# A change to a kernel

A Trainium2 kernel in raw Bass. Each change is traced through the code before it is run; then its result is given, and at the end why.

## The inputs

From the reference program:

~~~python
kernel_name = 'mk_seq_preln_d2_jaxref_r4_fa5cc8'
~~~

The reference program's inputs, by name, type and shape:

~~~text
L0_attn_hidden_states: float32 [16, 512, 256]
L0_attn_w_q: float32 [256, 256]
L0_attn_w_k: float32 [256, 256]
L0_attn_w_v: float32 [256, 256]
L0_attn_w_o: float32 [256, 256]
L0_ffn_fast_b: float32 [16, 16]
L0_ffn_w_fc: float32 [1024, 256]
L0_ffn_w_proj: float32 [256, 1024]
L0_ffn_u: float32 [1024, 16]
L0_ffn_v: float32 [16, 256]
L0_ffn_gate: float32 []
L1_attn_qkv_w: float32 [768, 256]
L1_attn_qkv_b: float32 [768]
L1_attn_out_w: float32 [256, 256]
L1_attn_out_b: float32 [256]
L1_ffn_W_in: float32 [2040, 256]
L1_ffn_b_in: float32 [2040]
L1_ffn_W_out: float32 [256, 2040]
~~~

## The kernel

This version passes the check below. Parts that the changes do not touch are left out, as marked.

~~~python
import concourse.bass as bass
from concourse import mybir
from contextlib import ExitStack
import numpy as np
F32 = mybir.dt.float32
F16 = mybir.dt.float16
ACT = mybir.ActivationFunctionType
ALU = mybir.AluOpType
AX = mybir.AxisListType
P = 128
B, S, D = 16, 512, 256
T = S // P
KD = D // P
# ... lines 14 to 20 left out
F0 = 1024
M0 = F0 // P
PAR, DEPTH = 8, 7
NODES = 2 ** (DEPTH + 1) - 1
INNER = 2 ** DEPTH - 1
LEAVES = NODES - INNER
EPS = 1e-5
RANK = 16
HI, LO = 0, 1
QPART = [HI, HI, LO]
KPART = [HI, LO, HI]
# ... lines 32 to 35 left out
NMR = 3 * (S // BLK)
# ... lines 37 to 46 left out
def build(nc, t, out):
    ctx = ExitStack()
    with ctx:
        def sb(name, shape, dt=F32):
            return ctx.enter_context(nc.sbuf_tensor(name, shape, dt))
        def sem(name):
            return ctx.enter_context(nc.semaphore(name))
        x = [sb(f"x{q}", [P, T, D]) for q in range(PAIR)]
        h = sb("h", [P, T, D])
        hT = [sb(f"hT{i}", [P, 2, KD, S], F16) for i in range(PAIR)]
# ... lines 57 to 60 left out
        wfc = sb("wfc", [P, 2, KD, F0], F16)
        wpt = sb("wpt", [P, M0, D], F16)
        sclb = sb("sclb", [P, 2, D])
        win = sb("win", [P, 2, KD, PAR, NODES], F16)
# ... lines 65 to 70 left out
        anc = sb("anc", [INNER, NODES], F16)
        thr = sb("thr", [P, 2])
        idf = sb("idf", [P, P])
        idb = sb("idb", [P, P], F16)
        gate = sb("gate", [P, 1])
        qst = sb("qst", [P, PAIR, H // 2, S], F16)
        kst = sb("kst", [P, PAIR, H // 2, S], F16)
        qk = sb("qk", [P, 2, S])
        parts = sb("parts", [P, 2, 4, S], F16)
        vn = sb("vn", [P, 2, T, H, 2 * HD])
        probs = sb("probs", [P, 2, T, G, S])
        oT = sb("oT", [P, NG + 1, S])
# ... lines 83 to 86 left out
        nrow = sb("nrow", [ROWS, 2, S], F16)
# ... lines 88 to 112 left out
        raw_fc = flat(0, 4).rearrange("p (k n) -> p k n", k=KD)
        raw_pr = flat(4, 8).rearrange("p (k n) -> p k n", k=M0)
        raw_attn = flat(8, 16).rearrange("p (w k n) -> p w k n", w=8, k=KD)
        raw_in = flat(16, 24)[:, 0:KD * PAR * NODES].rearrange("p (k n) -> p k n", k=KD)
        raw_out = flat(24, 32).rearrange("p (a l e) -> p a l e", a=PAR, l=2)
        qst32 = qst[:, 1].rearrange("p a s -> p (a s)").bitcast(F32)
        hT32 = hT[1][:].rearrange("p c k s -> p (c k s)").bitcast(F32)
        wout32 = wout[:].rearrange("p c a l e -> p (c a l e)").bitcast(F32)
        wfc32 = wfc[:].rearrange("p c k n -> p (c k n)").bitcast(F32)
        oT32 = oT[:].rearrange("p a s -> p (a s)")
        wabs, tgt = wout32[:, 0:M0 * D], wout32[:, M0 * D:2 * M0 * D]
        tlt, nhl = qst32, hT32
        scl, hlf = oT32[:, 0:F0], oT32[:, F0:2 * F0]
        fbs, vs = oT32[0:RANK, 2 * F0:2 * F0 + RANK], oT32[0:RANK, 2 * F0 + RANK:2 * F0 + RANK + D]
        uTs, g1 = wfc32[0:RANK, 0:F0], wfc32[0:RANK, F0:2 * F0]
        onesf, onesp = sclb[:, 0, 0:P], sclb[:, 1, 0:P]
# ... lines 129 to 136 stand in the diff
        tern = sem("tern")
        g1_ps = sem("g1_ps")
        g1_sb = sem("g1_sb")
        low_ps = sem("low_ps")
        ones_set = sem("ones_set")
        pool_set = sem("pool_set")
        vn_set = sem("vn_set")
        w_hi = sem("w_hi")
        w_lo = sem("w_lo")
        w_lo_pool = sem("w_lo_pool")
        w_scaled = sem("w_scaled")
        krows_in = sem("krows_in")
        x_in = [sem(f"x_in{q}") for q in range(PAIR)]
# ... lines 150 to 187 left out
        sq = sem("sq")
        sq_hi = sem("sq_hi")
        sq_lo = sem("sq_lo")
        lg_ps = sem("lg_ps")
        lg_act = sem("lg_act")
        dec_sb = sem("dec_sb")
        sel_ps = sem("sel_ps")
        masked_sb = sem("masked_sb")
        mhi_sb = sem("mhi_sb")
        mlo_sb = sem("mlo_sb")
        y_out = [sem(f"y_out{q}") for q in range(PAIR)]
        block = ctx.enter_context(nc.Block())
        by_k = "(k p) n -> p k n"
# ... lines 201 to 213 stand in the diff
            (raw_in, *(win[:, p].rearrange("p k a n -> p k (a n)") for p in (HI, LO))),
            (raw_out[0:INNER, :, 0, :], wout[0:INNER, HI, :, 0, :], wout[0:INNER, LO, :, 0, :]),
            (raw_out[0:LEAVES, :, 1, :], wout[0:LEAVES, HI, :, 1, :], wout[0:LEAVES, LO, :, 1, :]),
        ]
        OWN, FC = 3, 8
        POOLED = len(w_parts) - OWN - 1
        TERN = 18
        NORM = {0: 0, 1: 1, 2: 2, 4: 3, 3: 4, 5: 5, 6: 6, 7: 7}
        DONE = {0: 0, 2: 1, 1: 2, 3: 3, 4: 4, 5: 5, 6: 6, 7: 7}
        T_BANK = {0: (7, 6), 1: (7, 6), 2: (1, 7), 3: (6, 7), 4: (0, 1), 5: (6, 7), 6: (1, 7), 7: (7, 6)}
        Q_BANK = {0: (6, 7, 6, 7), 1: (6, 7, 7, 7), 4: (0, 1, 6, 7), 5: (7, 7, 7, 7)}
        V_BANK = {0: (6, 7), 1: (7, 7), 4: (0, 1), 5: (7, 7)}
        N_BANK = {0: (7, 7, 7, 7), 1: (7, 0, 1, 7), 4: (7, 7, 7, 7), 5: (7, 6, 7, 6)}
        A_BANK = {0: (7, 0), 1: (0, 1), 4: (7, 0), 5: (7, 6)}
        P_BANK = {0: (1, 0), 1: (7, 6), 4: (1, 0), 5: (7, 6)}
        FFN = {2: 0, 3: 1, 6: 2, 7: 3}
        NFFN = len(FFN)
        def group_at(ph, g):
            return NG if ph % 2 and g == 0 else g
        def nat_h(ph):
            return h2 if ph == 1 else h[:]
        row_bank = bank[7].bitcast(F16)[0:ROWS]
        def sel_at(a, leaf):
            return bank[leaf if a < TREES - 4 else 6 + leaf]
        @block.sync
        def _(sp):
            def load(q, wrap):
                sp.dma_start(x[q][:], t["x"][bass.ds(wrap * PAIR + q, 1)].rearrange("o (t p) d -> p (o t) d", p=P)).then_inc(x_in[q], 16)
# ... lines 242 to 252 stand in the diff
                    sp.wait_ge((qk_hi, qk_lo)[part], n * 4 + (c + 1))
                    for s in range(SLOTS):
                        if slots[s] == part:
                            for half in range(2):
                                sp.dma_start(dst[half * HALF + s * HD:half * HALF + (s + 1) * HD, ai % 2, hf * G:(hf + 1) * G, :],
                                             parts[half * HALF:(half + 1) * HALF, part, c, :]).then_inc(stack[hf], 16)
            def rows_up(n, ai, g):
                sp.wait_ge(mrow_sb, n * NG + (g + 1))
                for half in range(2):
                    sp.dma_start(qst[half * HALF + MROW:half * HALF + KROWS, ai % 2, 2 * g:2 * g + 2, :],
                                 nrow[half * (ROWS // 2):(half + 1) * (ROWS // 2), g % 2, :]).then_inc(mstack[g % 2], 16)
            def send(b, q):
                sp.wait_ge(x_upd, (b * PHASES + 6 + q) * 2 + 2)
                sp.dma_start(out[bass.ds(b * PAIR + q, 1)].rearrange("o (t p) d -> p (o t) d", p=P),
                             xs[q].rearrange("p a (b d) -> p (a b) d", b=2)).then_inc(y_out[q], 16)
            def replace(b, q):
                sp.wait_ge(ln_h, b * (PHASES * T) + (7 + q) * T)
                sp.dma_start(xs[q], halves(q)).then_inc(x_kept[q], 16)
                sp.wait_ge(x_kept[q], b * 16 + 16)
                if b + 1 < PAIRS:
                    load(q, b + 1)
            for c in range(4):
# ... lines 275 to 285 stand in the diff
                    n = b * NATT + ai
                    if ai % 2 == 0:
                        rows_up(n, ai, 1)
                        stack_up(n + 1, ai + 1, 0)
                        stack_up(n + 1, ai + 1, 1)
                        rows_up(n, ai, 2)
                        rows_up(n, ai, 3)
                        stack_up(n + 1, ai + 1, 2)
                        stack_up(n + 1, ai + 1, 3)
                        rows_up(n + 1, ai + 1, 0)
                    else:
                        for g in range(1, NG):
# ... lines 298 to 302 left out
                sp.wait_ge(pv_step, b * (NATT * H) + NATT * H)
# ... lines 304 to 315 left out
            for q in range(PAIR):
                sp.wait_ge(y_out[q], 16 * PAIRS)
            for q in range(PAIR):
                sp.wait_ge(x_in[q], 16 * PAIRS)
                sp.wait_ge(stack[q], (16 * 4 * SLOTS) * (PAIRS * NATT))
            sp.wait_ge(mstack[0], 64 * PAIRS * NATT)
        @block.gpsimd
        def _(pool):
# ... lines 324 to 327 left out
            def weights_low(i):
                raw, hi, lo = w_parts[i]
                pool.wait_ge(w_hi, i + 1)
                pool.wait_ge(w_scaled, i - OWN + (i < FC))
                nc.gpsimd.tensor_tensor(lo, raw, hi, ALU.subtract).then_inc(w_lo_pool, 1)
            def rstd_of(b, ph):
                pool.wait_ge(ln_mv, (b * PHASES + NORM[ph]) * 7 + 7)
                nc.gpsimd.tensor_tensor(rstd[:], vpe[:], mhalf[:], ALU.pow).then_inc(ln_rstd, 1)
            def qk_low(n, c):
                pool.wait_ge(qk_sb, n * 4 + (c + 1))
                nc.gpsimd.tensor_tensor(parts[:, LO, c, :], qk[:, c % 2, :], parts[:, HI, c, :], ALU.subtract).then_inc(qk_lo, 1)
# ... lines 339 to 363 left out
            def attention_even(b, ph):
                n, l = b * NATT + ATT[ph], ph // 4
                if l:
                    rstd_of(b, 5)
                split_maxima(n, l, 1)
                qk_low(n + 1, 0)
                split_maxima(n, l, 2)
                qk_low(n + 1, 1)
# ... lines 372 to 374 left out
                qk_low(n + 1, 2)
                split_maxima(n + 1, l, 0)
                qk_low(n + 1, 3)
            def attention_odd(b, ph):
                n, l = b * NATT + ATT[ph], ph // 4
                split_maxima(n, l, 1)
                split_maxima(n, l, 2)
                split_maxima(n, l, 3)
                if l:
                    add_bias(b, 1)
                rstd_of(b, ph + 1)
            def leaf_low(b, a):
                for leaf, rows in ((0, INNER), (1, LEAVES)):
                    pool.wait_ge(mhi_sb, b * (2 * TREES) + (2 * a + leaf + 1))
# ... lines 389 to 400 stand in the diff
                more = b + 1 < PAIRS
                attention_even(b, 0)
                attention_odd(b, 1)
                for c in range(M0):
                    square(b, c)
                ffn_residual(b, 0)
                rstd_of(b, 4)
                rstd_of(b, 3)
                n2 = b * NATT + 2
                for c in range(4):
                    qk_low(n2, c)
                square(b, 8)
                square(b, 9)
# ... lines 414 to 425 left out
                for a in range(TREES):
                    if a == 5:
                        rstd_of(b, 7)
                    if more and a == 6:
                        rstd_of(b + 1, 0)
                    if more and a == 9:
                        qk_low(n4, 0)
                        qk_low(n4, 1)
                    if more and a == 10:
                        rstd_of(b + 1, 1)
                    if more and a == 11:
                        qk_low(n4, 2)
                        qk_low(n4, 3)
# ... lines 439 to 442 left out
        def _(act):
            def weights_high(i):
                nc.scalar.activation(w_parts[i][1], w_parts[i][0], ACT.Copy, scale=WS).then_inc(w_hi, 1)
                if i >= OWN and i != FC:
                    nc.scalar.activation(w_parts[i][0], w_parts[i][0], ACT.Copy, scale=WS).then_inc(w_scaled, 1)
            def hT_high(b, ph, k):
                act.wait_ge(hT_ps, (b * PHASES + NORM[ph]) * KD + (k + 1))
                nc.scalar.activation(hT[ph % 2][:, HI, k, :], bank[T_BANK[ph][k]], ACT.Copy).then_inc(hT_hi, 1)
            def qk_read(n, ph, c):
# ... lines 452 to 455 left out
                src = bank[Q_BANK[ph][c]]
                nc.scalar.activation(parts[:, HI, c, :], src, ACT.Identity, scale=scale, bias=bias).then_inc(qk_hi, 1)
                if c >= 2:
                    act.wait_ge(qk_lo, n * 4 + (c - 1))
                nc.scalar.activation(qk[:, c % 2, :], src, ACT.Identity, scale=scale, bias=bias).then_inc(qk_sb, 1)
            def values(n, ph, j):
                act.wait_ge(v_ps, n * 2 + (j + 1))
                nc.scalar.activation(vn[:, ph % 2, 2 * j:2 * j + 2, :, 0:HD].rearrange("p t a d -> p (t a) d"),
                                     bank[V_BANK[ph][j]].rearrange("p (a d) -> p a d", d=HD), ACT.Copy, scale=1.0 / WS).then_inc(v_sb, 1)
            def row_read(n, g):
# ... lines 466 to 468 left out
                nc.scalar.activation(nrow[:, g % 2, :], row_bank[:, 0:S], ACT.Copy).then_inc(mrow_sb, 1)
            def out_read(n, ph, g):
                act.wait_ge(pv_step, n * H + (g + 1) * T)
                nc.scalar.activation(oT[:, group_at(ph, g), :], bank[6], ACT.Copy).then_inc(oT_sb, 1)
            def attn_high(n, ph, k):
                act.wait_ge(aT_ps, n * KD + (k + 1))
                nc.scalar.activation(hT[ph % 2][:, HI, k, :], bank[A_BANK[ph][k]], ACT.Copy).then_inc(aT_hi, 1)
            def exps(b, ph, s, hf):
                n, g = b * NATT + ATT[ph], s // G
                act.wait_ge(exp_ps, n * (2 * H) + (2 * s + hf + 1))
                if b == 0 and ph == 0 and s == 4 and hf == 0:
                    act.wait_ge(w_lo_pool, POOLED)
# ... lines 481 to 520 left out
                    if s == 14:
                        hT_high(b, nxt, 0)
                        hT_high(b, nxt, 1)
            def relu(b, c):
                act.wait_ge(fc_ps, b * UNITS + (c + 1))
                if c >= 4:
                    act.wait_ge(sq, b * UNITS + (c - 3))
                nc.scalar.activation(rr[:, c % 4, :], bank[2 + c % 2], ACT.Relu, scale=1.0 / WS).then_inc(relu_rd, 1)
            def square_high(b, c):
                act.wait_ge(sq, b * UNITS + (c + 1))
                nc.scalar.activation(rhi[:, c % M0, :], r2[:, c % 4, :], ACT.Copy).then_inc(sq_hi, 1)
            act.wait_ge(first_in, 16 * len(first_loads))
            for i in range(OWN):
# ... lines 534 to 539 stand in the diff
            values(0, 0, 0)
            values(0, 0, 1)
# ... lines 542 to 548 stand in the diff
            nc.scalar.activation(g1, ps[0:RANK, 0:2, :].rearrange("p a s -> p (a s)"), ACT.Copy).then_inc(g1_sb, 1)
# ... lines 550 to 560 stand in the diff
                more = b + 1 < PAIRS
                attention_even(b, 0)
                attention_odd(b, 1)
                n1 = b * NATT + 1
                relu(b, 0)
                relu(b, 1)
                square_high(b, 0)
                relu(b, 2)
                square_high(b, 1)
                out_read(n1, 1, NG - 1)
                for c in range(3, M0):
                    relu(b, c)
                    square_high(b, c - 1)
                square_high(b, M0 - 1)
                attn_high(n1, 1, 0)
# ... lines 576 to 596 left out
                for a in range(TREES):
                    for leaf, rows in ((1, LEAVES), (0, INNER)):
# ... lines 599 to 604 left out
                        nc.scalar.activation(actv[0:rows, a % 2, leaf, :], bank[2 + leaf][0:rows], ACT.Silu, scale=1.0 / WS,
# ... lines 606 to 626 left out
                    for leaf, rows in ((0, INNER), (1, LEAVES)):
# ... lines 628 to 632 left out
        def _(dve):
            def stats_of(q, tt):
                nc.vector.bn_stats(stats[:, tt, :], x[q][:, tt, :]).then_inc(ln_stats, 1)
            def arrived(b, q):
                dve.wait_ge(x_in[q], b * 16 + 16)
                for tt in range(T):
                    stats_of(q, tt)
            def moments(b, ph):
                m = b * PHASES + NORM[ph]
                even, odd = stats[:, :, 0:3], stats[:, :, 3:6]
                dve.wait_ge(ln_stats, m * T + T)
                nc.vector.tensor_tensor(mean[:], even[:, :, 1], odd[:, :, 1], ALU.add).then_inc(ln_mv, 1)
                nc.vector.tensor_tensor(dif[:], even[:, :, 1], odd[:, :, 1], ALU.subtract).then_inc(ln_mv, 1)
                nc.vector.tensor_tensor(vpe[:], even[:, :, 2], odd[:, :, 2], ALU.add).then_inc(ln_mv, 1)
                dve.wait_ge(ln_mv, m * 7 + 3)
                nc.vector.tensor_scalar(mean[:], mean[:], 0.5, None, ALU.mult).then_inc(ln_mv, 1)
                nc.vector.tensor_tensor(dif[:], dif[:], dif[:], ALU.mult).then_inc(ln_mv, 1)
                nc.vector.tensor_scalar(vpe[:], vpe[:], 1.0 / D, EPS, ALU.mult, ALU.add).then_inc(ln_mv, 1)
                dve.wait_ge(ln_mv, m * 7 + 6)
                nc.vector.scalar_tensor_tensor(vpe[:], dif[:], 0.25, vpe[:], ALU.mult, ALU.add).then_inc(ln_mv, 1)
            def normalise(b, ph):
                dve.wait_ge(ln_rstd, b * PHASES + (NORM[ph] + 1))
                for tt in range(T):
                    nc.vector.tensor_scalar(h[:, tt, :], x[ph % 2][:, tt, :], mean[:, tt:tt + 1], rstd[:, tt:tt + 1],
                                            ALU.subtract, ALU.mult).then_inc(ln_h, 1)
            def hT_low(b, ph, k):
                dve.wait_ge(hT_hi, (b * PHASES + NORM[ph]) * KD + (k + 1))
                nc.vector.tensor_tensor(hT[ph % 2][:, LO, k, :], bank[T_BANK[ph][k]], hT[ph % 2][:, HI, k, :], ALU.subtract).then_inc(hT_lo, 1)
            def values(n, ph, j):
                dve.wait_ge(v_ps, n * 2 + (j + 1))
                nc.vector.scalar_tensor_tensor(
                    vn[:, ph % 2, 2 * j:2 * j + 2, :, 0:HD],
                    bank[V_BANK[ph][j]].rearrange("p (t a d) -> p t a d", t=2, d=HD), 1.0 / WS,
                    bv[:].rearrange("p (o a d) -> p o a d", o=1, d=HD).to_broadcast([P, 2, H, HD]), ALU.mult, ALU.add).then_inc(v_sb, 1)
            def maxima(n, l, e, tts):
                u, half, slot = e // G % 2, e % 2, e % G // 2
                for tt in tts:
                    dve.wait_ge(max_ps, n * (H * T) + (T * e + tt + 1))
                    if l == 0:
                        nc.vector.tensor_reduce(nmax[:, u, 2 * tt + half, :, slot], bank[tt % 2].rearrange("p (a s) -> p a s", s=BLK),
                                                AX.X, ALU.max, negate=True).then_inc(max_rd, 1)
                    else:
                        nc.vector.tensor_reduce(nmax[:, u, 2 * tt + half, 0, slot:slot + 1], bank[tt % 2],
                                                AX.X, ALU.max, negate=True).then_inc(max_rd, 1)
            def natural(n, ph, tt):
                nat = bank[N_BANK[ph][tt]].rearrange("p (a c) -> p a c", c=2 * HD)
# ... lines 679 to 684 left out
            def attn_low(n, ph, k):
                dve.wait_ge(aT_hi, n * KD + (k + 1))
                nc.vector.tensor_tensor(hT[ph % 2][:, LO, k, :], bank[A_BANK[ph][k]], hT[ph % 2][:, HI, k, :], ALU.subtract).then_inc(aT_lo, 1)
            def attn_residual(b, ph, half):
# ... lines 689 to 692 left out
                nc.vector.scalar_tensor_tensor(halves(q)[:, half, :], bank[P_BANK[ph][half]], 1.0 / WS, halves(q)[:, half, :],
# ... lines 694 to 699 left out
            def ffn_scale(b, q):
                for half in range(2):
                    dve.wait_ge(acc_ps, (b * NFFN + q) * 2 + (half + 1))
                    nc.vector.tensor_tensor(scaled[:, half, :], bank[4 + half], sclb[:].rearrange("p a d -> p (a d)"), ALU.mult).then_inc(scl_mul, 1)
            def tree_residual(b, q):
                dve.wait_ge(x_kept[q], b * 16 + 16)
                for half in range(2):
                    dve.wait_ge(acc_ps, (b * NFFN + 2 + q) * 2 + (half + 1))
                    nc.vector.scalar_tensor_tensor(xs[q][:, half, :], bank[4 + half], 1.0 / WS, xs[q][:, half, :],
# ... lines 709 to 712 left out
            def attention_even(b, ph):
                n, l, nxt = b * NATT + ATT[ph], ph // 4, ph + 1
                for s in range(H):
# ... lines 716 to 720 left out
                    if s == 1 and l:
                        normalise(b, 5)
# ... lines 723 to 731 left out
                    if s == 0 and l:
                        moments(b, 5)
            def attention_odd(b, ph):
                n, l, nxt = b * NATT + ATT[ph], ph // 4, ph + 1
                for s in range(H):
# ... lines 737 to 747 left out
                    if s == 12:
                        moments(b, nxt)
                        normalise(b, nxt)
# ... lines 751 to 757 left out
            def tern_fc():
                dve.wait_ge(mean_ps, 2)
# ... lines 760 to 764 left out
                nc.vector.tensor_tensor(v3(tgt, KD, F0), raw_fc, bc(hlf, KD, F0), ALU.is_gt).then_inc(tern, 1)
                nc.vector.tensor_tensor(v3(tlt, KD, F0), raw_fc, bc(nhl, KD, F0), ALU.is_lt).then_inc(tern, 1)
                dve.wait_ge(tern, 5)
                nc.vector.tensor_tensor(v3(tgt, KD, F0), v3(tgt, KD, F0), v3(tlt, KD, F0), ALU.subtract).then_inc(tern, 1)
                dve.wait_ge(tern, 6)
                nc.vector.tensor_tensor(v3(tgt, KD, F0), v3(tgt, KD, F0), raw_fc, ALU.subtract).then_inc(tern, 1)
                dve.wait_ge(tern, 7)
                nc.vector.tensor_tensor(raw_fc, raw_fc, v3(tgt, KD, F0), ALU.add).then_inc(tern, 1)
                dve.wait_ge(tern, 8)
                nc.vector.tensor_tensor(raw_fc, raw_fc, bc(scl, KD, F0), ALU.mult).then_inc(tern, 1)
            def tern_pr():
                dve.wait_ge(mean_ps, 3)
                for i in range(2):
                    nc.vector.tensor_scalar_max(sclb[:, i, :], bank[4][:, 0:D], 1e-5).then_inc(tern, 1)
# ... lines 779 to 787 left out
                for k in range(KD):
                    dve.wait_ge(low_ps, 2 * (k + 1))
                    nc.vector.scalar_tensor_tensor(
                        raw_fc[:, k, :], ps[:, [2, 6][k]:[2, 6][k] + 2, :].rearrange("p a s -> p (a s)"), gate[:, 0:1],
                        raw_fc[:, k, :], ALU.mult, ALU.add).then_inc(tern, 1)
                dve.wait_ge(tern, TERN)
            def weights_low(i):
                raw, hi, lo = w_parts[i]
                dve.wait_ge(w_hi, i + 1)
                nc.vector.scalar_tensor_tensor(lo, raw, WS, hi, ALU.mult, ALU.subtract).then_inc(w_lo, 1)
            nc.vector.memset(onesf, 1.0 / D).then_inc(ones_set, 1)
            nc.vector.memset(onesp, 1.0 / F0).then_inc(ones_set, 1)
            arrived(0, 0)
            moments(0, 0)
            normalise(0, 0)
            for i in range(OWN):
# ... lines 804 to 809 stand in the diff
            tern_pr()
            weights_low(FC)
            for e in range(4, LEAD):
                maxima(0, 0, e, range(T))
# ... lines 814 to 822 stand in the diff
                attention_odd(b, 1)
                n1 = b * NATT + 1
                square_low(b, 0)
                square_low(b, 1)
                for tt in range(3):
                    natural(n1, 1, tt)
                square_low(b, 2)
                natural(n1, 1, 3)
                for c in range(3, M0):
                    square_low(b, c)
                ffn_scale(b, 0)
                attn_low(n1, 1, 0)
# ... lines 835 to 837 left out
                moments(b, 4)
                attn_residual(b, 1, 0)
                attn_residual(b, 1, 1)
                normalise(b, 4)
# ... lines 842 to 845 left out
                moments(b, 3)
                normalise(b, 3)
# ... lines 848 to 863 left out
                for a in range(TREES):
# ... lines 865 to 867 left out
                    nc.vector.tensor_scalar(dec[0:INNER, a % 2, :], bank[2][0:INNER], binw[0:INNER, a % PAR, 0:1], 0.0,
# ... lines 869 to 880 left out
                    if a == 5:
                        moments(b, 7)
                        normalise(b, 7)
# ... lines 884 to 886 left out
                    if more and a == 6:
                        arrived(b + 1, 0)
                        moments(b + 1, 0)
                    if more and a == 7:
                        normalise(b + 1, 0)
# ... lines 892 to 896 left out
                    if more and a == 10:
                        arrived(b + 1, 1)
                        moments(b + 1, 1)
# ... lines 900 to 904 left out
                    for leaf, rows in ((0, INNER), (1, LEAVES)):
# ... lines 906 to 912 left out
                    if more and a == 10:
                        normalise(b + 1, 1)
# ... lines 915 to 923 left out
        def _(pe):
            mm = nc.tensor.matmul
            PRODUCTS = ((HI, HI), (LO, HI), (HI, LO))
            def by_weight(out_ps, w, col, width, src, arrive=None):
                for k in range(KD):
                    if arrive:
                        arrive(k)
                    for i, (a, c) in enumerate(PRODUCTS):
                        ins = mm(out_ps, w[:, a, k, col:col + width], src[:, c, k, :], start=k + i == 0, stop=k == KD - 1 and i == 2)
                return ins
            def by_token(out_ps, w, tt, src):
                for k in range(KD):
                    for i, (a, c) in enumerate(PRODUCTS):
                        ins = mm(out_ps, src[:, c, k, tt * P:(tt + 1) * P], w[:, a, k, :], start=k + i == 0, stop=k == KD - 1 and i == 2)
                return ins
            def transposed(b, ph, k):
                m = b * PHASES + NORM[ph]
                pe.wait_ge(ln_h, m * T + T)
                for tt in range(T):
                    i = nc.tensor.transpose(bank[T_BANK[ph][k]][:, tt * P:(tt + 1) * P], h[:, tt, k * P:(k + 1) * P], idf[:])
# ... lines 944 to 947 left out
            def qk_unit(n, ph, c, part=None):
                l, out_ps = ph // 4, bank[Q_BANK[ph][c]]
                for k in range(KD):
                    if part in (None, k):
                        for i, (a, d) in enumerate(PRODUCTS):
                            ins = mm(out_ps, (wq, wk)[c % 2][l][:, a, k, c // 2 * P:c // 2 * P + P], hT[ph % 2][:, d, k, :],
# ... lines 954 to 956 left out
            def v_unit(n, ph, j, part=None):
                l = ph // 4
                for i in range(2):
                    if part in (None, i):
                        ins = by_token(bank[V_BANK[ph][j]][:, i * D:(i + 1) * D], wv[l], 2 * j + i, hT[ph % 2])
                if part in (None, 1):
                    ins.then_inc(v_ps, 1)
            def maxima(n, ai, e, tt, first=True):
# ... lines 965 to 970 left out
                mm(bank[tt % 2], qst[lo:hi, ai % 2, e // 2, tt * P:(tt + 1) * P], kst[lo:hi, ai % 2, e // 2, :],
                   start=True, stop=True).then_inc(max_ps, 1)
            def maxima_rows(n, g):
                pe.wait_ge(msplit, n * (4 * NG) + 4 * (g + 1))
                for tt in range(T):
                    i = nc.tensor.transpose(row_bank[:, tt * P:(tt + 1) * P], npart[:, g % 2, tt, :], idb[:])
                i.then_inc(mrow_ps, 1)
            def scores(n, ai, s, kt):
                lo, hi = s % 2 * HALF, s % 2 * HALF + KROWS
                i = mm(bank[2 + kt], kst[lo:hi, ai % 2, s // 2, kt * P:(kt + 1) * P], qst[lo:hi, ai % 2, s // 2, :], start=True, stop=True)
                if kt % 2:
                    i.then_inc(exp_ps, 1)
            def weighted(n, ai, g, kt, halves=(0, 1)):
# ... lines 984 to 989 left out
                lo, hi = halves[0] * (S // 2), (halves[-1] + 1) * (S // 2)
                for j in range(G):
                    i = mm(bank[6][32 * j:32 * j + 32, lo:hi], vn[:, ai % 2, kt, G * g + j, :], probs[:, g % 2, kt, j, lo:hi],
                           start=kt == 0 and 0 in halves, stop=kt == T - 1 and 1 in halves, skip_group_check=True)
                if 1 in halves:
                    i.then_inc(pv_step, 1)
            def natural(n, ph, tt):
                for g in range(NG):
                    i = nc.tensor.transpose(bank[N_BANK[ph][tt]][:, g * P:(g + 1) * P], oT[:, group_at(ph, g), tt * P:(tt + 1) * P], idf[:])
                i.then_inc(nat_ps, 1)
            def attn_T(n, ph, k):
                for tt in range(T):
                    i = nc.tensor.transpose(bank[A_BANK[ph][k]][:, tt * P:(tt + 1) * P], nat_h(ph)[:, tt, k * P:(k + 1) * P], idf[:])
                i.then_inc(aT_ps, 1)
            def projected(n, ph, half):
# ... lines 1005 to 1010 stand in the diff
                        maxima(*ahead, kt)
                    if kt % 2 == 0:
                        if s == 0:
                            if ph % 2:
                                pe.wait_ge(exp_rd, n * (2 * H) + (hf - 1))
                            if ph == 4 and hf:
                                pe.wait_ge(scl_mul, b * (2 * PAIR) + 2 * PAIR)
                        else:
                            pe.wait_ge(exp_rd, n * (2 * H) + (2 * s + hf - 1))
                    scores(n, ATT[ph], s, kt)
            def attention_even(b, ph):
                ai, nxt = ATT[ph], ph + 1
                n = b * NATT + ai
                for s in range(H):
                    ahead = (n, ai, s + LEAD) if s + LEAD < H else (n + 1, ai + 1, s + LEAD - H)
                    if s % G == 0:
                        g = s // G
                        pe.wait_ge(mstack[g % 2], n * (2 * 32) + 32 * (g // 2 + 1))
                    pair_of_tiles(b, ph, n, ahead, s, 0)
                    split = s in ((4, 5, 9, 13, 14) if nxt == 1 else (5, 9, 13, 14))
                    if s == G and nxt == 1:
# ... lines 1032 to 1038 stand in the diff
                        transposed(b, nxt, 0)
                        transposed(b, nxt, 1)
                    if s == 1 and nxt == 1:
                        hT_read(b, nxt, 0)
                        maxima_rows(n, 1)
                    if s == 2 and nxt == 1:
                        hT_read(b, nxt, 1)
                        qk_unit(n + 1, nxt, 0)
                    if s == 3 and nxt == 1:
                        pe.wait_ge(mrow_sb, n * NG + 2)
                        qk_unit(n + 1, nxt, 1)
                    if s == 1 and nxt == 5:
                        maxima_rows(n, 1)
# ... lines 1052 to 1138 left out
            def hidden(b, c):
# ... lines 1140 to 1145 left out
                by_weight(bank[2 + c % 2], wfc, c % M0 * P, P, hT[c // M0], arrive).then_inc(fc_ps, 1)
            def project(b, c):
                k = c % M0
                pe.wait_ge(sq_lo, b * UNITS + (c + 1))
                for tt in range(T):
                    for part in (rhi, rlo):
                        i = mm(bank[4 + tt // 2][:, tt % 2 * D:(tt % 2 + 1) * D], part[:, k, tt * P:(tt + 1) * P], wpt[:, k, :],
# ... lines 1153 to 1155 left out
            def logits(b, a):
                if a >= 1:
                    pe.wait_ge(lg_act, b * (2 * TREES) + 2 * a)
                for leaf, rows in ((0, INNER), (1, LEAVES)):
# ... lines 1160 to 1163 left out
                    by_weight(bank[2 + leaf][0:rows], win[:, :, :, a % PAR, :], leaf * INNER, rows, hT[a // PAR], arrive).then_inc(lg_ps, 1)
            def select(b, a):
# ... lines 1166 to 1168 left out
                for leaf, rows in ((0, INNER), (1, LEAVES)):
                    mm(sel_at(a, leaf)[0:rows], anc[:, leaf * INNER:leaf * INNER + rows], dec[0:INNER, a % 2, :],
                       start=True, stop=True).then_inc(sel_ps, 1)
            def tree_sum(b, a):
                c = a % PAR
                for leaf, rows in ((0, INNER), (1, LEAVES)):
                    pe.wait_ge(mlo_sb, b * (2 * TREES) + (2 * a + leaf + 1))
                    for tt in range(T):
                        for j, (part, w) in enumerate(((mhi, HI), (mhi, LO), (mlo, HI))):
                            i = mm(bank[4 + tt // 2][:, tt % 2 * D:(tt % 2 + 1) * D], part[0:rows, a % 2, leaf, tt * P:(tt + 1) * P],
                                   wout[0:rows, w, c, leaf, :], start=c == 0 and leaf == 0 and j == 0 and tt % 2 == 0,
                                   stop=c == PAR - 1 and leaf == 1 and j == 2, skip_group_check=True)
                        if c == PAR - 1 and leaf == 1 and tt % 2:
                            i.then_inc(acc_ps, 1)
            pe.wait_ge(first_in, 16 * len(first_loads))
            transposed(0, 0, 0)
            transposed(0, 0, 1)
            pe.wait_ge(w_lo, OWN)
            hT_read(0, 0, 0)
# ... lines 1188 to 1193 stand in the diff
            v_unit(0, 0, 1)
            pe.wait_ge(v_sb, 1)
# ... lines 1196 to 1207 stand in the diff
            pe.wait_ge(abs_done, 2)
            for k in range(M0):
                i = mm(bank[4][:, 0:D], onesp, wabs[:, k * D:(k + 1) * D], start=k == 0, stop=k == M0 - 1)
            i.then_inc(mean_ps, 1)
            pe.wait_ge(g1_sb, 1)
            pe.wait_ge(tern, 1)
            pe.wait_ge(qk_sb, 4)
            for k in range(KD):
                for j in range(2):
                    mm(bank[[2, 6][k] + j], vs[:, k * P:(k + 1) * P], g1[:, j * S:(j + 1) * S],
                       start=True, stop=True).then_inc(low_ps, 1)
            pe.wait_ge(krows_in, 32)
            pe.wait_ge(stack[0], 16 * 4 * SLOTS)
# ... lines 1221 to 1226 left out
            pe.wait_ge(w_lo, OWN + 1)
            pe.wait_ge(ones_set, 4)
            for b in range(PAIRS):
                more = b + 1 < PAIRS
                attention_even(b, 0)
                if b == 0:
                    pe.wait_ge(w_lo_pool, POOLED)
# ... lines 1234 to 1245 left out
                pe.wait_ge(oT_sb, n1 * NG + NG)
                natural(n1, 1, 0)
                natural(n1, 1, 1)
                natural(n1, 1, 2)
                hidden(b, 4)
                project(b, 2)
                pe.wait_ge(attn_sb, n1 * T + 1)
                natural(n1, 1, 3)
                for c in range(5, M0):
                    hidden(b, c)
                    project(b, c - 2)
                project(b, 6)
                project(b, 7)
# ... lines 1259 to 1270 stand in the diff
                qk_unit(n2, 4, 1)
                transposed(b, 3, 0)
                transposed(b, 3, 1)
                pe.wait_ge(qk_sb, n2 * 4 + 1)
                v_unit(n2, 4, 0)
                pe.wait_ge(qk_sb, n2 * 4 + 2)
                v_unit(n2, 4, 1)
                hT_read(b, 3, 0)
                qk_unit(n2, 4, 2)
                hT_read(b, 3, 1)
                qk_unit(n2, 4, 3)
                hidden(b, 8)
                hidden(b, 9)
# ... lines 1284 to 1290 left out
                lead_tiles(n2, 2, 0)
                lead_tiles(n2, 2, 1)
                project(b, 8)
                for c in range(11, UNITS):
                    lead_tiles(n2, 2, 2 * (c - 11) + 2)
                    hidden(b, c)
                    lead_tiles(n2, 2, 2 * (c - 11) + 3)
                    project(b, c - 2)
                    if c == UNITS - 1:
                        pe.wait_ge(qk_sb, n2 * 4 + 4)
                        maxima_rows(n2, 0)
                lead_tiles(n2, 2, 12)
# ... lines 1303 to 1308 stand in the diff
                weighted(n3, 3, NG - 1, 0)
                for a in range(TREES):
                    logits(b, a)
                    if a == 0:
                        weighted(n3, 3, NG - 1, 1)
                    if a == 1:
                        weighted(n3, 3, NG - 1, 2)
                        weighted(n3, 3, NG - 1, 3)
                    if a == 2:
                        pe.wait_ge(oT_sb, n3 * NG + NG)
                        natural(n3, 5, 0)
                        natural(n3, 5, 1)
# ... lines 1321 to 1366 left out
                        pe.wait_ge(masked_sb, b * (2 * TREES) + 2 * a)
                        pe.wait_ge(qk_sb, n4 * 4 + 4)
                    if more and a >= 12:
                        lead_tiles(n4, 0, 0 if a == 12 else 3 + 3 * (a - 13))
                    select(b, a)
                    if more and a >= 12:
                        lead_tiles(n4, 0, 1 + 3 * (a - 12))
                tree_sum(b, TREES - 2)
                if more:
                    lead_tiles(n4, 0, 11)
                pe.wait_ge(masked_sb, b * (2 * TREES) + 2 * TREES)
                if more:
# ... lines 1379 to 1386 stand in the diff
def constants():
    anc = np.zeros((INNER, NODES), np.float32)
    right = np.zeros(NODES, np.float32)
    for node in range(NODES):
        c = node
        while c:
            parent = (c - 1) // 2
            turn = c - 2 * parent - 1
            anc[parent, node] = 1.0 if turn else -1.0
            right[node] += turn
            c = parent
    thr = np.zeros((P, 2), np.float32)
    thr[:INNER, 0] = right[:INNER]
    thr[:LEAVES, 1] = right[INNER:]
    krows = np.zeros((NMR, H, S), np.float32)
    for r in range(NMR):
        blk = r % (S // BLK)
        krows[r, :, blk * BLK:(blk + 1) * BLK] = 1.0
    return {"anc": bits(anc), "thr": thr, "krows": bits(krows.reshape(NMR, H * S)),
            "idf": np.eye(P, dtype=np.float32), "idb": bits(np.eye(P, dtype=np.float32))}
def by_feature(w):
    return w.reshape(-1, H // HH, HH // 2, 2, HD).transpose(0, 1, 3, 4, 2).reshape(-1, D)
def kernel(**inp):
# ... lines 1410 to 1414 left out
    b_in = a["L1_ffn_b_in"].reshape(PAR, NODES)
    bias_in = np.zeros((P, PAR, 2), b_in.dtype)
    bias_in[:INNER, :, 0] = b_in[:, :INNER].T
    bias_in[:LEAVES, :, 1] = b_in[:, INNER:].T
    data = {
        "x": a["L0_attn_hidden_states"],
        "wq0": by_feature(a["L0_attn_w_q"]), "wk0": by_feature(a["L0_attn_w_k"]), "wv0": a["L0_attn_w_v"], "wo0": a["L0_attn_w_o"],
        "wfcT": a["L0_ffn_w_fc"].T, "wprT": a["L0_ffn_w_proj"].T,
        "fast_b": a["L0_ffn_fast_b"], "uT": a["L0_ffn_u"].T, "v": a["L0_ffn_v"],
        "gate": np.broadcast_to(a["L0_ffn_gate"].reshape(1, 1), (P, 1)),
# ... lines 1425 to 1428 left out
        "winT": a["L1_ffn_W_in"].T, "woutT": a["L1_ffn_W_out"].T,
# ... lines 1430 to 1437 left out
    out = nc.dram_tensor("out_0", (B, S, D), F32, kind="ExternalOutput").ap()
# ... lines 1439 to 1441 left out
~~~

## The check

Each version is built for the chip and then run in the instruction-level simulator with its race detector on. The run must end, and the outputs must be finite and agree with the reference within bounds. A version can fail by a data race, a semaphore race, a deadlock, NaN or inf, wrong values, a read of memory that it has not written, or a refusal by the build. The simulator fills memory that was never written with NaN and refuses most reads of bytes that still belong to an earlier tile.

## Change 1, to the kernel above

~~~diff
--- before.py
+++ after.py
@@ -129,8 +129,10 @@
         ps = ctx.enter_context(nc.psum_tensor("ps", [P, 8, S], F32))
         bank = [ps[:, i, :] for i in range(8)]
         first_in = sem("first_in")
+        fc_in = sem("fc_in")
         ffn_in = sem("ffn_in")
         attn_in = sem("attn_in")
+        winT_in = sem("winT_in")
         tree_in = sem("tree_in")
         abs_done = sem("abs_done")
         mean_ps = sem("mean_ps")
@@ -201,13 +203,16 @@
         names = (t["wq0"], t["wk0"], t["wv0"], t["wo0"], t["wqkvT"][:, 0:D], t["wqkvT"][:, D:2 * D], t["wqkvT"][:, 2 * D:3 * D], t["wo1T"])
         attn_loads = [(raw_attn[:, i], w.rearrange(by_k, p=P)) for i, w in enumerate(names)]
         first_loads = [(idf[:], t["idf"]), *attn_loads[0:3], (idb[:], t["idb"].bitcast(F16))]
-        ffn_loads = [(raw_fc, t["wfcT"].rearrange(by_k, p=P)), (fbs, t["fast_b"]), (uTs, t["uT"]), (vs, t["v"]), (gate[:], t["gate"]),
+        fc_load = (raw_fc, t["wfcT"].rearrange(by_k, p=P))
+        ffn_loads = [(fbs, t["fast_b"]), (uTs, t["uT"]), (vs, t["v"]), (gate[:], t["gate"]),
                      (raw_pr, t["wprT"].rearrange(by_k, p=P))]
         other_loads = [*attn_loads[3:], (bqk[:], t["bqk"]), (bv[:], t["bv"]), (bin_[:], t["bin"].rearrange("p (a n) -> p a n", n=2)),
                        (anc[:], t["anc"].bitcast(F16)), (bo[:], t["bo"]), (thr[:], t["thr"])]
         out_rows = t["woutT"].rearrange("(a n) e -> n a e", n=NODES)
-        tree_loads = [(raw_in, t["winT"].rearrange(by_k, p=P)),
-                      (raw_out[0:INNER, :, 0, :], out_rows[0:INNER]), (raw_out[0:LEAVES, :, 1, :], out_rows[INNER:NODES])]
+        winT_load = (raw_in, t["winT"].rearrange(by_k, p=P))
+        even = INNER // 16 * 16
+        tree_loads = [(raw_out[0:even, :, 0, :], out_rows[0:even]), (raw_out[0:LEAVES, :, 1, :], out_rows[INNER:NODES]),
+                      (raw_out[even:INNER, :, 0, :], out_rows[even:INNER])]
         attn_parts = [(raw_attn[:, 4 * l + i], w[l][:, HI], w[l][:, LO]) for l in range(2) for i, w in enumerate((wq, wk, wv, wo))]
         w_parts = attn_parts + [
             (raw_fc, wfc[:, HI], wfc[:, LO]),
@@ -242,11 +247,13 @@
             load(0, 0)
             for dst, src in first_loads:
                 sp.dma_start(dst, src).then_inc(first_in, 16)
+            sp.dma_start(*fc_load).then_inc(fc_in, 16)
+            load(1, 0)
+            for dst, src in ffn_loads:
+                sp.dma_start(dst, src).then_inc(ffn_in, 16)
             for half in range(2):
                 sp.dma_start(kst[half * HALF + MROW:half * HALF + KROWS].rearrange("p q a s -> p (q a) s"),
                              t["krows"].bitcast(F16).rearrange("r (a s) -> r a s", a=H)).then_inc(krows_in, 16)
-            for dst, src in ffn_loads:
-                sp.dma_start(dst, src).then_inc(ffn_in, 16)
             def stack_up(n, ai, c):
                 hf, (dst, slots) = c // 2, ((qst, QPART), (kst, KPART))[c % 2]
                 for part in (HI, LO):
@@ -275,11 +282,10 @@
                 stack_up(0, 0, c)
             for dst, src in other_loads:
                 sp.dma_start(dst, src).then_inc(attn_in, 16)
-            load(1, 0)
-            sp.dma_start(*tree_loads[0]).then_inc(tree_in, 16)
+            sp.dma_start(*winT_load).then_inc(winT_in, 16)
+            for dst, src in tree_loads:
+                sp.dma_start(dst, src).then_inc(tree_in, 16)
             rows_up(0, 0, 0)
-            for dst, src in tree_loads[1:]:
-                sp.dma_start(dst, src).then_inc(tree_in, 16)
             for b in range(PAIRS):
                 more = b + 1 < PAIRS
                 for ai in range(NATT):
@@ -389,12 +395,14 @@
                     nc.gpsimd.tensor_tensor(mlo[0:rows, a % 2, leaf, :], masked[0:rows, a % 2, leaf, :],
                                             mhi[0:rows, a % 2, leaf, :], ALU.subtract).then_inc(mlo_sb, 1)
             rstd_of(0, 0)
-            for c in range(4):
-                qk_low(0, c)
+            qk_low(0, 0)
+            qk_low(0, 1)
+            rstd_of(0, 1)
+            qk_low(0, 2)
+            qk_low(0, 3)
             for i in range(OWN, FC):
                 weights_low(i)
             split_maxima(0, 0, 0)
-            rstd_of(0, 1)
             for i in range(FC + 1, len(w_parts)):
                 weights_low(i)
             for b in range(PAIRS):
@@ -534,6 +542,8 @@
                 weights_high(i)
             hT_high(0, 0, 0)
             hT_high(0, 0, 1)
+            act.wait_ge(fc_in, 16)
+            nc.scalar.activation(wabs, raw_fc.rearrange("p k n -> p (k n)"), ACT.Abs).then_inc(abs_done, 1)
             qk_read(0, 0, 0)
             qk_read(0, 0, 1)
             act.wait_ge(vn_set, 1)
@@ -542,7 +552,6 @@
             qk_read(0, 0, 2)
             qk_read(0, 0, 3)
             act.wait_ge(ffn_in, 16 * len(ffn_loads))
-            nc.scalar.activation(wabs, raw_fc.rearrange("p k n -> p (k n)"), ACT.Abs).then_inc(abs_done, 1)
             act.wait_ge(mean_ps, 2)
             nc.scalar.activation(wabs, raw_pr.rearrange("p k n -> p (k n)"), ACT.Abs).then_inc(abs_done, 1)
             act.wait_ge(g1_ps, 2)
@@ -550,11 +559,13 @@
             act.wait_ge(attn_in, 16 * len(other_loads))
             for i in range(OWN, FC):
                 weights_high(i)
+            act.wait_ge(winT_in, 16)
+            weights_high(FC + 1)
             act.wait_ge(tern, TERN)
             weights_high(FC)
             row_read(0, 0)
             act.wait_ge(tree_in, 16 * len(tree_loads))
-            for i in range(FC + 1, len(w_parts)):
+            for i in range(FC + 2, len(w_parts)):
                 weights_high(i)
             act.wait_ge(w_lo_pool, FC - OWN)
             for b in range(PAIRS):
@@ -804,6 +815,9 @@
                 weights_low(i)
             hT_low(0, 0, 0)
             hT_low(0, 0, 1)
+            arrived(0, 1)
+            moments(0, 1)
+            normalise(0, 1)
             tern_fc()
             for e in range(4):
                 maxima(0, 0, e, range(T))
@@ -814,9 +828,6 @@
             dve.wait_ge(attn_in, 16 * len(other_loads))
             nc.vector.tensor_scalar_mul(bqk[:, 0:4:2], bqk[:, 0:4:2], QSCALE).then_inc(ones_set, 1)
             nc.vector.tensor_scalar_mul(binw[:], bin_[:], WS).then_inc(ones_set, 1)
-            arrived(0, 1)
-            moments(0, 1)
-            normalise(0, 1)
             for b in range(PAIRS):
                 more = b + 1 < PAIRS
                 attention_even(b, 0)
@@ -1005,6 +1016,9 @@
                 for i in range(2):
                     ins = by_token(bank[P_BANK[ph][half]][:, i * D:(i + 1) * D], wo[ph // 4], 2 * half + i, hT[ph % 2])
                 ins.then_inc(proj_ps, 1)
+            def keep_going(k, free):
+                for _ in range(k):
+                    mm(free, idb[:], wfc[:, HI, 0, 0:S], start=True, stop=True)
             def pair_of_tiles(b, ph, n, ahead, s, hf):
                 for kt in (2 * hf, 2 * hf + 1):
                     if ahead:
@@ -1032,7 +1046,11 @@
                         pe.wait_ge(qk_sb, (n + 1) * 4 + 1)
                     if s >= G:
                         weighted(n, ai, s // G - 1, s % G, (0,) if split else (0, 1))
+                    if s == 0 or (s == 1 and nxt == 5):
+                        keep_going(4, bank[6])
                     pair_of_tiles(b, ph, n, ahead, s, 1)
+                    if s == 0 and nxt == 5:
+                        keep_going(4, bank[6])
                     if split:
                         weighted(n, ai, s // G - 1, s % G, (1,))
                     if s == 0 and nxt == 1:
@@ -1188,6 +1206,12 @@
             hT_read(0, 0, 1)
             qk_unit(0, 0, 0)
             qk_unit(0, 0, 1)
+            pe.wait_ge(ones_set, 2)
+            pe.wait_ge(abs_done, 1)
+            for j in range(2):
+                for k in range(KD):
+                    i = mm(bank[2 + j], onesf, wabs[:, k * F0 + j * S:k * F0 + (j + 1) * S], start=k == 0, stop=k == KD - 1)
+                i.then_inc(mean_ps, 1)
             pe.wait_ge(qk_sb, 1)
             v_unit(0, 0, 0)
             pe.wait_ge(qk_sb, 2)
@@ -1196,12 +1220,6 @@
             qk_unit(0, 0, 2)
             pe.wait_ge(v_sb, 2)
             qk_unit(0, 0, 3)
-            pe.wait_ge(ones_set, 2)
-            pe.wait_ge(abs_done, 1)
-            for j in range(2):
-                for k in range(KD):
-                    i = mm(bank[2 + j], onesf, wabs[:, k * F0 + j * S:k * F0 + (j + 1) * S], start=k == 0, stop=k == KD - 1)
-                i.then_inc(mean_ps, 1)
             pe.wait_ge(ffn_in, 16 * len(ffn_loads))
             for j in range(2):
                 mm(bank[j][0:RANK], fbs, uTs[:, j * S:(j + 1) * S], start=True, stop=True).then_inc(g1_ps, 1)
@@ -1259,12 +1277,15 @@
                 pe.wait_ge(attn_sb, n1 * T + T)
                 attn_T(n1, 1, 0)
                 attn_T(n1, 1, 1)
+                keep_going(6, bank[2])
                 pe.wait_ge(aT_hi, n1 * KD + KD)
                 pe.wait_ge(aT_lo, n1 * KD + KD)
                 projected(n1, 1, 0)
                 projected(n1, 1, 1)
+                keep_going(9, bank[2])
                 transposed(b, 4, 0)
                 transposed(b, 4, 1)
+                keep_going(7, bank[2])
                 hT_read(b, 4, 0)
                 hT_read(b, 4, 1)
                 qk_unit(n2, 4, 0)
@@ -1303,6 +1324,7 @@
                 project(b, 14)
                 lead_tiles(n2, 2, 13)
                 project(b, 15)
+                keep_going(8, bank[2])
                 attention_even(b, 4)
                 attention_odd(b, 5)
                 n3, n4 = b * NATT + 3, (b + 1) * NATT
@@ -1379,8 +1401,11 @@
                     maxima_rows(n4, 0)
                 tree_sum(b, TREES - 1)
                 if more:
+                    keep_going(2, bank[6])
                     lead_tiles(n4, 0, 12)
+                    keep_going(4, bank[6])
                     lead_tiles(n4, 0, 13)
+                    keep_going(3, bank[6])
                 pe.wait_ge(x_upd, (b + 1) * (2 * PHASES))
 def bits(c):
     return c.astype(np.float16).view(np.uint16)
~~~

### Trace

1. The diff, in order.
 - Semaphores: new `fc_in` and `winT_in`.
 - Load lists: `wfcT` leaves `ffn_loads` (now 5 entries), `winT` leaves `tree_loads`, and the inner `woutT` rows split at `even`.
 - SP: `fc_load`, `load(1, 0)` and `ffn_loads` move before `krows`. `winT_load` and `tree_loads` come before `rows_up(0, 0, 0)`.
 - Pool: `rstd_of(0, 1)` moves between `qk_low(0, 1)` and `qk_low(0, 2)`.
 - ACT: the first Abs into `wabs` moves before `qk_read(0, 0, 0)`. `weights_high(FC + 1)` moves before `weights_high(FC)`, and the last loop starts at `FC + 2`.
 - DVE: `arrived/moments/normalise(0, 1)` move before `tern_fc()`.
 - PE: the mean matmuls into banks 2 and 3 move before `v_unit(0, 0, 0)`. `keep_going` writes bank 2 or 6 from `idb` and `wfc[:, HI, 0, 0:S]`, at eight places.

2. Load lists. `INNER` = 127, so `even` = 112: rows 0:112 and 112:127 cover 0:127, and `LEAVES` rows 0:128 go to the other `l` index. There are three tree loads, and the wait `16 * len(tree_loads)` = 48 follows the list. `ffn_in` is 80 with five loads, again by `len`. The waits adjust themselves.

3. Who now waits for `raw_fc`? ACT does `act.wait_ge(fc_in, 16)` before the Abs. PE then waits `abs_done >= 1` and increments `mean_ps` to 2, and `tern_fc` begins with `dve.wait_ge(mean_ps, 2)`. DVE's in-place writes of `raw_fc` therefore follow both the DMA and the Abs read. `gate`, `fbs`, `uTs`, `vs` and `raw_pr` remain under `ffn_in`, waited by ACT before the second Abs and by PE before the `fbs` matmul. `tern_pr` waits `mean_ps` 3, which comes after those. Closed.

4. `wabs` reuse: the second Abs waits `mean_ps` 2, so the first mean matmuls have finished reading. Banks 2 and 3 are not in `Q_BANK[0]` (6,7,6,7) or `V_BANK[0]` (6,7), so moving the mean matmuls forward meets no pending reader there. PE's later `low_ps` writes to bank 2 still follow `tern >= 1`. Lines 760 to 764, which read the means, are left out, but nothing changed between them and that wait.

5. Does moving norm (0,1) forward overwrite `h`, `vpe` or `rstd` too soon?
 - `hT_low(0, 0, 1)` waits `hT_hi` 2, which follows `hT_ps` 2, so both transposes of `h` are over.
 - `moments(0, 1)` writes `vpe` after `normalise(0, 0)` waited `ln_rstd` 1, so Pool's first read is finished.
 - Pool's second `rstd` waits `ln_mv` 14, and DVE, a strict FIFO in the Trainium skill's TensorE page, reaches that after `normalise(0, 0)`.
 - `x_in[1]` is waited by `arrived(0, 1)`.

6. Deadlock through that move? `normalise(0, 1)` needs `ln_rstd` 2. Pool gives it after `qk_low(0, 1)`, which needs `qk_sb` 2. ACT gives that after `qk_read(0, 0, 1)`, whose PE unit needs only `hT_lo` 2, produced before DVE blocks. The `c >= 2` reads wait `qk_lo` 1 and 2, both issued before `rstd_of(0, 1)`. PE's new early wait on `abs_done` 1 depends on ACT and `fc_in` only. No cycle appears.

7. Weight indices. `attn_parts` has 8 entries (0 to 7), then 8 = `raw_fc`, 9 = `raw_in`, 10 and 11 = `raw_out`; `OWN` = 3, `FC` = 8. Each `weights_high(i)` increments `w_hi` once, whatever `i` is. A consumer of part `i` does `wait_ge(w_hi, i + 1)`, which assumes ascending order. ACT's order is now:
 - parts 0, 1, 2: `w_hi` 3
 - parts 3 to 7: `w_hi` 8
 - `act.wait_ge(winT_in, 16)`, `weights_high(9)`: `w_hi` 9
 - `act.wait_ge(tern, TERN)`, `weights_high(8)`: `w_hi` 10
 - parts 10, 11: `w_hi` 11, 12

8. Pool under this order. For `i` = 9 it waits `w_hi` 10 and `w_scaled` 9 - 3 + 0 = 6. Part 3 to 7 scalings give 5 and part 9 gives the sixth, so both the high part and the scaled raw are ready. Parts 10 and 11 wait 11 and 12 with `w_scaled` 7 and 8. Correct. `POOLED` = 12 - 3 - 1 = 8 matches.

9. DVE under this order. Question: what satisfies `weights_low(FC)`? After `tern_pr()`, which ends with `dve.wait_ge(tern, TERN)`, it does `dve.wait_ge(w_hi, i + 1)` = 9, then reads `raw_fc` and `hi` = `wfc[:, HI]`. The ninth increment comes from `weights_high(9)`, which writes `win[:, HI]`. The writer of `wfc[:, HI]` is the tenth. Both ACT's `weights_high(8)` and DVE's `weights_low(8)` are released by `tern` 18, and nothing puts the read after the write.

10. Could another edge order them? In `tern_pr` the visible waits are `mean_ps`, `low_ps` and `tern`; all are met before ACT may start part 8, since ACT itself waits `tern` 18. So no wait finished before DVE's read can imply ACT's completion. If `winT` arrives late, DVE is released by part 9 and ACT has not begun part 8. If it arrives early, the two run together. Either way DVE reads `wfc[:, HI]` unordered with ACT's write. Most of those bytes were never written before (only rows 0:16 held `uTs` and `g1`).

11. Is it a semaphore race? All `w_hi` increments come from ACT, in one fixed order, and the ninth is always part 9. The wait is met by a determinate but wrong increment, so the fault is in the data accesses.

12. `keep_going` reads `wfc[:, HI, 0, 0:S]`. PE's guard before the loop is `pe.wait_ge(w_lo, OWN + 1)`, which used to imply `w_hi` 9 from part 8. It now implies only part 9, so this read at `attention_even(0, 0)`, `s` = 0, rests on the same missing edge unless an unseen wait covers it.

13. `keep_going` banks, briefly. Bank 6 at `s` = 0 of phase 0: its last reader, `tern_pr`, precedes `w_lo` 4. At the tail, `masked_sb` `2 * TREES` precedes the write to bank 6. Bank 2 after `project(b, 7)`: `sq_lo` implies the relu reads are past. After `project(b, 15)` it is the same. In `attention_even`, `weighted` starts bank 6 with `start` true only from `s >= G`. Shapes are 128x128 fp16 by 512 columns, one bank. No separate fault found.

14. Weighing. Loads, norm move, mean move and scratch matmuls trace clean apart from step 12. The swap of parts 8 and 9 leaves `weights_low(FC)` unordered with the ACT write of `wfc[:, HI]` on every schedule, and it is met first. The forecast is a data race on `wfc`; an unwritten-memory report from the same read is the alternative appearance.

Verdict before the run: it fails with a data race (chance of passing: 3 in 100).

### Result

The version failed with a data race.

~~~text
RaceCondition: Single-core race (core 0)
READ(wfc) without proper synchronization with prior op WRITE(wfc) which is Activation instruction #31, but this READ is only synchronized with Activation instructions through #29.
Prior Instruction I-4080 : ACT Activation wait:S[tern]>=18 out=[dt.float16@wfc_set:[[4096, 128], [1, 2048]]] in=[dt.float32@probs_set:[[16384, 128], [1, 2048]], 0, 64, 0] func=ActivationFunctionType.Copy  update:S[w_hi]++1
Current Instruction I-9464 : DVE TensorScalarPtr wait:S[w_hi]>=9 out=[dt.float16@wfc_set+2048:[[4096, 128], [1, 2048]]] in=[dt.float32@probs_set:[[16384, 128], [1, 2048]], 64, dt.float16@wfc_set:[[4096, 128], [1, 2048]]] op0=AluOpType.mult reverse0=False op1=AluOpType.subtract reverse1=False apply_transpose=False is_tensor_scalar_addr=False is_scalar_tensor_tensor=True is_tensor_tensor_scan=False negate_second_output=False  update:S[w_lo]++1
~~~

## Trying a fix

Step 9 found this: I-9464 is DVE's `weights_low(FC)`, released at `w_hi` 9 by `weights_high(9)`; I-4080 is ACT's `weights_high(8)`, the tenth increment. The read of `wfc[:, HI]` needs count 10; raising only this wait keeps the new order and restores step 12's guard.

~~~diff
--- before.py
+++ after.py
@@ -805,5 +805,5 @@
             def weights_low(i):
                 raw, hi, lo = w_parts[i]
-                dve.wait_ge(w_hi, i + 1)
+                dve.wait_ge(w_hi, i + 1 + (i == FC))
                 nc.vector.scalar_tensor_tensor(lo, raw, WS, hi, ALU.mult, ALU.subtract).then_inc(w_lo, 1)
             nc.vector.memset(onesf, 1.0 / D).then_inc(ones_set, 1)
~~~

Parts 0 to 2 keep their counts; part 8 now waits for its own tenth increment, and `w_lo` 4 again covers the `keep_going` reads of `wfc`. Pool's counts already fit, as step 8 holds. ACT reaches part 8 from `winT_in` and `tern` 18, neither needing this DVE instruction, so no cycle appears. The remaining risk is a fault of the scratch matmuls or moved loads that the early stop hid behind left-out lines. Chance of passing: 88 in 100.

The patched version passed the check.

The run confirms that the higher count orders DVE's read behind part 8 and that no hidden fault stops the check; the patched version was not run on a chip. The patch cures the fault and keeps the whole change, giving up only DVE's early start. Pool's `weights_low` for part 9 still waits `w_hi` 10, one more than its data needs: safe, but the slip's other trace, which 9 would mend.

## Why change 1 failed

A count released by one engine's fixed series of increments names a position in that series, not a part index. The rule comes from the code: `weights_high` raises `w_hi` by one whatever `i` is. Before the change ACT issued the parts in index order, so `i + 1` named the right writer. On a chip DVE could read wrong values too (not run), since the Trainium skill's overview page says engines synchronize only through semaphores and calls unsynced access a real hazard.

The trace in hindsight. The forecast was right; steps 7 and 9 decided it.
- Step 1: "at eight places". The diff has nine `keep_going` calls.
- Step 10: "only rows 0:16 held `uTs` and `g1`". `wfc[:, HI]` is 4096 bytes per partition, exactly `uTs`; `g1` lies in the LO half.
- Step 12: "rests on the same missing edge". Before `keep_going`, PE waits `mstack[0]` for 32. That comes from `rows_up(0, 0, 0)` after `mrow_sb` 1, raised by `row_read(0, 0)`, which ACT issues after part 8. With ACT in order, the write is over, so the `w_lo` guard that the try restores is a second cover.

Step 13 leaves the phase 4 bank 6 calls untraced, where lines are left out. The patched version keeps them, and the check accepts them.

To carry over. When a change reorders producers that share one counting semaphore, recount which producer gives each value and compare it with every consumer's index-based wait, separately for each consuming engine.
